# A change to a kernel

A Trainium2 kernel in Tile. Each change is traced through the code before it is run; then its result is given, and at the end why.

## The inputs

From the reference program:

~~~python
kernel_name = 'mk_prb_d1_jaxref_r4_e43d69'
_drawn_inputs = setup_inputs
def setup_inputs(seed: int=0):
    np.random.seed(seed)
    _w = jnp.asarray
    def _L0_attn_setup():
        import jax, jax.numpy as jnp
        import numpy as np
        import math
        D_MODEL = 256
        NUM_HEADS = 16
        D_HEAD = D_MODEL // NUM_HEADS
        N_FREQ = D_HEAD // 2 + 1
        COMPRESSION_RATIO = 0.5
        def _spectral_filter(t, mask):
            tf = jnp.fft.rfft(t, axis=-1)
            tf = tf * mask
            return jnp.fft.irfft(tf, n=t.shape[-1], axis=-1).astype(t.dtype)
        key = jax.random.key(seed)
        k_x, k_qkv, k_out, k_b, k_m = jax.random.split(key, 5)
        B, S = (2, 512)
        x = jax.random.normal(k_x, (B, S, D_MODEL), dtype=jnp.float32)
        w_qkv = jax.random.normal(k_qkv, (D_MODEL, 3 * D_MODEL), dtype=jnp.float32) / math.sqrt(D_MODEL)
        w_out = jax.random.normal(k_out, (D_MODEL, D_MODEL), dtype=jnp.float32) / math.sqrt(D_MODEL)
        b_out = jax.random.normal(k_b, (D_MODEL,), dtype=jnp.float32) * 0.01
        init_logit = math.log(COMPRESSION_RATIO / (1.0 - COMPRESSION_RATIO))
        mask_logits = init_logit + 0.1 * jax.random.normal(k_m, (N_FREQ,), dtype=jnp.float32)
        return {'x': x, 'w_qkv': w_qkv, 'w_out': w_out, 'b_out': b_out, 'mask_logits': mask_logits}
    _L0_attn_in = _L0_attn_setup()
    def _L0_ffn_setup():
        import jax, jax.numpy as jnp
        import numpy as np
        import math
        BETA = 0.9
        THRESHOLD = 1.0
        NUM_STEPS = 5
        ALPHA = 2.0
        @jax.custom_vjp
        def spike_fn(u):
            return (u > 0).astype(u.dtype)
        def _spike_fwd(u):
            return (spike_fn(u), u)
        def _spike_bwd(u, g):
            s = jnp.pi / 2.0 * ALPHA * u
            return (g * (ALPHA / 2.0) / (1.0 + s * s),)
        spike_fn.defvjp(_spike_fwd, _spike_bwd)
        key = jax.random.key(seed)
        k1, k2, k3 = jax.random.split(key, 3)
        n_embd = 256
        x = jax.random.normal(k1, (4, 512, n_embd), dtype=jnp.float32)
        W_fc = jax.random.normal(k2, (4 * n_embd, n_embd), dtype=jnp.float32) / math.sqrt(n_embd)
        W_proj = jax.random.normal(k3, (n_embd, 4 * n_embd), dtype=jnp.float32) / math.sqrt(4 * n_embd)
        return {'x': x, 'W_fc': W_fc, 'W_proj': W_proj}
    _L0_ffn_in = _L0_ffn_setup()
    _d = {'L0_attn_x': _L0_attn_in['x'], 'L0_attn_w_qkv': _L0_attn_in['w_qkv'], 'L0_attn_w_out': _L0_attn_in['w_out'], 'L0_attn_b_out': _L0_attn_in['b_out'], 'L0_attn_mask_logits': _L0_attn_in['mask_logits'], 'L0_ffn_W_fc': _L0_ffn_in['W_fc'], 'L0_ffn_W_proj': _L0_ffn_in['W_proj']}
    _x0 = _d['L0_attn_x']
    _d['L0_attn_x'] = jax.random.normal(jax.random.fold_in(jax.random.key(seed), 1), (2, 2048, 256), dtype=_x0.dtype)
    del _x0
    return _d
def setup_inputs(seed=0):
    import zlib
    import numpy as np
    out = dict(_drawn_inputs(seed))
    spreads = {}
    factors = {'L0_attn_b_out': 7.009, 'L0_attn_mask_logits': 35.705}
    for name, (base, spread) in spreads.items():
        noise = np.random.default_rng([zlib.crc32(name.encode()), seed]).standard_normal(out[name].shape)
        drawn = base * np.exp(spread * noise) if base else spread * noise
        out[name] = jnp.asarray(drawn.astype(out[name].dtype))
    for name, factor in factors.items():
        out[name] = (out[name] * factor).astype(out[name].dtype)
    return out
~~~

## The kernel

This version passes the check below.

~~~python
import math
from collections import deque
from contextlib import ExitStack, contextmanager, nullcontext
import numpy as np
import concourse.bass as bass
import concourse.tile as tile
from concourse import mybir
from concourse.bass import ds
from concourse.masks import make_identity
from concourse._compat import with_exitstack
F32 = mybir.dt.float32
FR = mybir.dt.float32r
I32 = mybir.dt.int32
AF = mybir.ActivationFunctionType
ALU = mybir.AluOpType
AX = mybir.AxisListType
B, S, D = 2, 2048, 256
H, DH = 16, 16
FF = 1024
P = 128
CH = 512
NCHB = S // CH
KT = S // P
NPR = H // 2
HS = S // 2
VW = 3 * DH
BETA, NSTEP = 0.9, 5
EPS = 1e-5
SHIFT = 30.0
PRO = ('0L 0t 0T w 1L', '0q 0Q 1t 0k 1T 0K w 0v 0V 2L 0n 0m w 1q 1Q 2t 1k 2T 1K w 1v 1V 3L 1n 1m w 2q 2Q 3t 2k 3T 2K w 2v 2V w 2n 2m 3k 3K w 3v 3V f 3m u 3q f f 3Q f f 3n f f f f')
RATE = 0.37
@with_exitstack
def block_kernel(ctx: ExitStack, tc: tile.TileContext, x, w_qkv, w_out, b_out, mask_logits, w_fc, w_proj, basis, out):
    nc = tc.nc
    PSUM = bass.MemoryType.PSUM
    xf = x.rearrange("b s d -> (b s) d")
    of = out.rearrange("b s d -> (b s) d")
    qd = tc.dram_tile([B, H, 2 * DH + 2, S], F32, name="qd")
    kd = tc.dram_tile([B, H, 2 * DH, S], F32, name="kd")
    vd = tc.dram_tile([B, NPR, P, KT * 2 * DH], F32, name="vd")
    ad = tc.dram_tile([B, H, S, DH], F32, name="ad")
    xd = tc.dram_tile([B * NCHB, P, 2 * CH], F32, name="xd")
    based = tc.dram_tile([B * S, D], F32, name="based")
    const = ctx.enter_context(tc.tile_pool(name="const", bufs=1))
    run = ctx.enter_context(ExitStack())
    fp = run.enter_context(tc.tile_pool(name="fp", bufs=1))
    ps_a = run.enter_context(tc.tile_pool(name="ps_a", bufs=1, space=PSUM))
    ps_f = run.enter_context(tc.tile_pool(name="ps_f", bufs=1, space=PSUM))
    qp = run.enter_context(tc.tile_pool(name="qp", bufs=2))
    def f32(ap):
        return ap.bitcast(F32)
    def copy(eng, dst, src):
        (nc.scalar.copy if eng is nc.scalar else eng.tensor_copy)(dst, src)
    def split(hi, lo, src, eng):
        copy(eng, hi, src)
        nc.vector.tensor_tensor(lo, src, f32(hi), ALU.subtract)
    def mm3(o, ah, al, bh, bl, first, last):
        nc.tensor.matmul(o, al, bh, start=first, stop=False)
        nc.tensor.matmul(o, ah, bl, start=False, stop=False)
        nc.tensor.matmul(o, ah, bh, start=False, stop=last)
    def bank_fill(name):
        return ps_f.tile([P, 512], F32, tag="f", name=name)
    wq_h = const.tile([P, 2, 3 * D], FR, tag="wq_h", name="wq_h")
    wq_l = const.tile([P, 2, 3 * D], FR, tag="wq_l", name="wq_l")
    wo_h = const.tile([P, 2, D], FR, tag="wo_h", name="wo_h")
    wo_l = const.tile([P, 2, D], FR, tag="wo_l", name="wo_l")
    fc_h = const.tile([P, 2, FF], FR, tag="fc_h", name="fc_h")
    fc_l = const.tile([P, 2, FF], FR, tag="fc_l", name="fc_l")
    pj_h = const.tile([P, 8, D], FR, tag="pj_h", name="pj_h")
    pj_l = const.tile([P, 8, D], FR, tag="pj_l", name="pj_l")
    bo = const.tile([P, D], F32, tag="bo", name="bo")
    near = const.tile([1, 1], I32, tag="near", name="near")
    km = const.tile([H, B], F32, tag="km", name="km")
    ok = const.tile([H, 2 * B + 2], F32, tag="ok", name="ok")
    nhalf = const.tile([P, 4], F32, tag="nhalf", name="nhalf")
    hones = const.tile([P, 2, H], FR, tag="hones", name="hones")
    kss = [const.tile([P, S], FR, tag=f"ks_{i}", name=f"ks_{i}") for i in range(2)]
    vps = [const.tile([P, KT * VW + DH], F32, tag=f"vp_{i}", name=f"vp_{i}") for i in range(2)]
    ident = const.tile([P, P], F32, tag="ident", name="ident")
    kmx = {}
    def load_x(c, wk, queue, bufs):
        t = wk.tile([P, 4, D], F32, tag="x", name=f"x_{c}", bufs=bufs)
        queue.dma_start(t, xf[c * CH:(c + 1) * CH, :].rearrange("(j p) d -> p j d", p=P))
        return t
    def project(c, xt, bank, ev, wk):
        b, cb = divmod(c, NCHB)
        cols = slice(cb * CH, (cb + 1) * CH)
        t_ = {}
        def norm():
            st = wk.tile([P, 4, 6], F32, tag="st", name=f"st_{c}")
            mv = wk.tile([P, 4, 2], F32, tag="mv", name=f"mv_{c}")
            for j in range(4):
                nc.vector.bn_stats(st[:, j, :], xt[:, j, :])
                nc.vector.bn_aggr(mv[:, j, :], st[:, j, :])
            ve = wk.tile([P, 4], F32, tag="ve", name=f"ve_{c}")
            nc.vector.tensor_scalar_add(ve, mv[:, :, 1], EPS)
            rs = wk.tile([P, 4], F32, tag="rs", name=f"rs_{c}")
            nc.gpsimd.tensor_tensor(rs, ve, nhalf, ALU.pow)
            t2 = wk.tile([P, 4], F32, tag="t2", name=f"t2_{c}")
            nc.vector.tensor_mul(t2, rs, rs)
            nc.vector.tensor_mul(t2, t2, ve)
            nc.vector.tensor_scalar(t2, t2, -0.5, 1.5, ALU.mult, ALU.add)
            nc.vector.tensor_mul(rs, rs, t2)
            t_["xn"] = wk.tile([P, 4, D], F32, tag="xn", name=f"xn_{c}")
            for j in range(4):
                nc.vector.tensor_scalar(t_["xn"][:, j, :], xt[:, j, :], mv[:, j, 0:1], rs[:, j:j + 1], ALU.subtract, ALU.mult)
        def turn(o):
            if o == 0:
                t_["xh"] = wk.tile([P, 2, CH], FR, tag="xh", name=f"xh_{c}")
                t_["xl"] = wk.tile([P, 2, CH], FR, tag="xl", name=f"xl_{c}")
            t = bank(f"xt_{c}_{o}")
            for j in range(4):
                nc.tensor.transpose(t[:, j * P:(j + 1) * P], t_["xn"][:, j, o * P:(o + 1) * P], ident)
            xT = xt[:, 2 * o:2 * o + 2, :]
            copy(ev, xT, t.rearrange("p (j d) -> p j d", j=2))
            split(t_["xh"][:, o, :], t_["xl"][:, o, :], xT.rearrange("p j d -> p (j d)"), nc.vector)
            if o == 1:
                nc.sync.dma_start(xd[c], xt.rearrange("p j d -> p (j d)"))
        def q_or_k(w, g):
            col = w * D + g * P
            t = bank(f"qk_{c}_{w}_{g}")
            for o in range(2):
                mm3(t, wq_h[:, o, col:col + P], wq_l[:, o, col:col + P], t_["xh"][:, o, :], t_["xl"][:, o, :], o == 0, o == 1)
            th = wk.tile([P, CH], FR, tag="qh", name=f"qh_{c}_{w}_{g}", bufs=2)
            tl = wk.tile([P, CH], FR, tag="ql", name=f"ql_{c}_{w}_{g}", bufs=2)
            split(th, tl, t, ev)
            dst = (qd, kd)[w][b, 8 * g:8 * g + 8]
            for n, part in enumerate((th, tl)):
                nc.sync.dma_start(dst[:, n * DH:(n + 1) * DH, cols], f32(part))
            sq = t_["sq", w, g] = wk.tile([P, CH], FR, tag=f"sq{2 * w * (ev is nc.scalar) + g}", name=f"sq_{c}_{w}_{g}", bufs=1)
            if ev is nc.scalar:
                nc.scalar.activation(sq, t, AF.Square)
            else:
                nc.vector.tensor_mul(sq, f32(th), f32(th))
        def values_of(u):
            if u == 0:
                t_["v"] = wk.tile([P, NPR, 4, 2 * DH], F32, tag="vst", name=f"vst_{c}")
            vst = t_["v"]
            t = bank(f"v_{c}_{u}").rearrange("p (j d) -> p j d", j=2)
            for j in range(2):
                r = (2 * u + j) * P
                for o in range(2):
                    mm3(t[:, j, :], t_["xh"][:, o, r:r + P], t_["xl"][:, o, r:r + P], wq_h[:, o, 2 * D:], wq_l[:, o, 2 * D:], o == 0, o == 1)
                copy(ev, vst[:, :, 2 * u + j, :], t[:, j, :].rearrange("p (r e) -> p r e", e=2 * DH))
            if u == 1:
                n = 4 * 2 * DH
                nc.sync.dma_start(vd[b, :, :, cb * n:(cb + 1) * n].rearrange("r p n -> p r n"), vst.rearrange("p r j n -> p r (j n)"))
        def norms(w):
            t = bank(f"nps_{c}_{w}")
            for g in range(2):
                nc.tensor.matmul(t[0:H, :], hones[:, g, :], t_["sq", w, g], start=g == 0, stop=g == 1)
            if w == 0:
                nq = wk.tile([H, CH], FR, tag="nq", name=f"nq_{c}", bufs=1)
                nc.vector.tensor_scalar_mul(nq, t[0:H, :], -0.505)
                nc.sync.dma_start(qd[b, :, 2 * DH, cols], f32(nq))
                return
            if cb == 0:
                kmx[b] = const.tile([H, NCHB], F32, tag=f"kmx_{b}", name=f"kmx_{b}")
            nc.vector.reduce_max(kmx[b][:, cb:cb + 1], t[0:H, :], axis=AX.X)
            if cb == NCHB - 1:
                nc.vector.reduce_max(km[:, b:b + 1], kmx[b], axis=AX.X)
                nc.vector.tensor_scalar_mul(km[:, b:b + 1], km[:, b:b + 1], -0.505)
                kr = wk.tile([H, CH], FR, tag="nq", name=f"kr_{b}", bufs=1)
                nc.vector.tensor_copy(kr, km[:, b:b + 1].to_broadcast((H, CH)))
                nc.sync.dma_start(qd[b, :, 2 * DH + 1, :].rearrange("h (g s) -> h g s", g=NCHB), f32(kr).unsqueeze(1).to_broadcast((H, NCHB, CH)))
        return {"L": norm, "t": lambda: turn(0), "T": lambda: turn(1),
                "q": lambda: q_or_k(0, 0), "Q": lambda: q_or_k(0, 1), "k": lambda: q_or_k(1, 0), "K": lambda: q_or_k(1, 1),
                "v": lambda: values_of(0), "V": lambda: values_of(1), "n": lambda: norms(0), "m": lambda: norms(1)}
    done = set()
    later = deque()
    def vector(n):
        while n and later:
            before = next(i for i in reversed(nc.cur_bb.bb.instructions) if i.engine == mybir.EngineType.DVE)
            try:
                with tc.issue_after(before):
                    next(later[0])
                n -= 1
            except StopIteration:
                later.popleft()
    def range_of(wk):
        for n in range(2 * B):
            b, half = divmod(n, 2)
            sh = wk.tile([H, HS], F32, tag=("x", "xn")[half], name=f"sh_{n}")
            nc.sync.dma_start(sh, qd[b, :, 2 * DH, half * HS:(half + 1) * HS])
            yield nc.vector.tensor_reduce(ok[:, n:n + 1], sh, axis=AX.X, op=ALU.min)
        qm, kn = ok[:, 2 * B:2 * B + 1], ok[:, 2 * B + 1:2 * B + 2]
        yield nc.vector.tensor_reduce(qm, ok[:, 0:2 * B], axis=AX.X, op=ALU.min)
        yield nc.vector.tensor_reduce(kn, km, axis=AX.X, op=ALU.min)
        yield nc.vector.tensor_tensor(qm, qm, kn, ALU.add)
        yield nc.vector.tensor_single_scalar(qm, qm, -SHIFT, op=ALU.is_ge)
        yield nc.vector.memset(kn, 1.0)
        t = bank_fill("near")
        nc.tensor.matmul(t[0:1, 0:1], qm, kn, start=True, stop=True)
        yield nc.vector.tensor_copy(near, t[0:1, 0:1])
    def ffn(c, bank, ev):
        xh = fp.tile([P, 2, CH], FR, tag="fxh", name=f"fxh_{c}")
        xl = fp.tile([P, 2, CH], FR, tag="fxl", name=f"fxl_{c}")
        for o in range(2):
            xT = fp.tile([P, CH], F32, tag="r", name=f"xT_{c}_{o}", bufs=2)
            nc.sync.dma_start(xT, xd[c, :, o * CH:(o + 1) * CH])
            split(xh[:, o, :], xl[:, o, :], xT, nc.vector)
        yield
        for u in range(2):
            row = c * CH + u * 256
            xu = fp.tile([P, 2, D], F32, tag="xb", name=f"xb_{c}_{u}", bufs=2)
            nc.sync.dma_start(xu, xf[row:row + 256, :].rearrange("(j p) d -> p j d", p=P))
            for j in range(2):
                nc.gpsimd.tensor_tensor(xu[:, j, :], xu[:, j, :], bo, ALU.add)
            t0 = u * 256
            hh = fp.tile([P, 8, 256], FR, tag="hh", name=f"hh_{c}_{u}")
            hl = fp.tile([P, 8, 256], FR, tag="hl", name=f"hl_{c}_{u}")
            for g in range(4):
                t = bank(f"h_{c}_{u}_{g}").rearrange("p (f t) -> p f t", f=2)
                for f in range(2):
                    col = (2 * g + f) * P
                    for o in range(2):
                        mm3(t[:, f, :], fc_h[:, o, col:col + P], fc_l[:, o, col:col + P],
                            xh[:, o, t0:t0 + 256], xl[:, o, t0:t0 + 256], o == 0, o == 1)
                r = fp.tile([P, 2, 256], F32, tag="r", name=f"r_{c}_{u}_{g}", bufs=2)
                if ev[1] is nc.scalar:
                    nc.scalar.activation(r, t, AF.Relu)
                else:
                    nc.vector.tensor_scalar_max(r, t, 0.0)
                nc.vector.tensor_mul(r, r, r)
                copy(ev[1], hh[:, 2 * g:2 * g + 2, :], r)
                nc.vector.tensor_tensor(hl[:, 2 * g:2 * g + 2, :], r, f32(hh[:, 2 * g:2 * g + 2, :]), ALU.subtract)
                yield
            t = bank(f"y_{c}_{u}").rearrange("p (j d) -> p j d", j=2)
            for j in range(2):
                for f in range(8):
                    mm3(t[:, j, :], hh[:, f, j * P:(j + 1) * P], hl[:, f, j * P:(j + 1) * P],
                        pj_h[:, f, :], pj_l[:, f, :], f == 0, f == 7)
                    if f in (3, 7) and (j, f) != (1, 7):
                        yield
            y = fp.tile([P, 2, D], F32, tag="y", name=f"y_{c}_{u}")
            nc.vector.tensor_copy(y, t)
            n = fp.tile([P, 2, D], F32, tag="n", name=f"n_{c}_{u}")
            cnt = fp.tile([P, 2, D], F32, tag="cnt", name=f"cnt_{c}_{u}")
            un = fp.tile([P, 2, D], F32, tag="un", name=f"un_{c}_{u}")
            def step(y=y, n=n, cnt=cnt, un=un):
                yield nc.vector.scalar_tensor_tensor(un, n, BETA, y, ALU.mult, ALU.subtract)
                yield nc.vector.scalar_tensor_tensor(n, n, -1.0, un, ALU.is_lt, ALU.add)
                yield nc.vector.scalar_tensor_tensor(cnt, n, -1.0, cnt, ALU.is_lt, ALU.add)
            def lif(u=u, row=row, y=y, n=n, cnt=cnt, xu=xu, step=step):
                yield nc.vector.tensor_scalar_mul(n, y, -1.0)
                yield nc.vector.tensor_single_scalar(cnt, n, -1.0, op=ALU.is_lt)
                for _ in range(1, NSTEP):
                    yield from step()
                yield nc.vector.scalar_tensor_tensor(xu, cnt, 1.0 / NSTEP, xu, ALU.mult, ALU.add)
                nc.sync.dma_start(based[row:row + 256, :].rearrange("(j p) d -> p j d", p=P), xu)
                if u == 1:
                    done.add(("ffn", c))
            later.append(lif())
            yield
    units = [(b, half, pr) for b in range(B) for half in range(2) for pr in range(NPR)]
    stacks = {}
    def load_unit(u):
        b, half, pr = units[u]
        qs = qp.tile([P, HS], FR, tag="qs", name=f"qs_{u}")
        ks, vp = kss[u % 2], vps[u % 2]
        for i in range(2):
            h, r = 2 * pr + i, 64 * i
            ks_, qs_, qh = f32(ks), f32(qs), qd[b, h, :, half * HS:(half + 1) * HS]
            nc.sync.dma_start(ks_[r:r + 2 * DH, :], kd[b, h])
            nc.sync.dma_start(ks_[r + 2 * DH:r + 3 * DH, :], kd[b, h, 0:DH])
            nc.sync.dma_start(qs_[r:r + DH, :], qh[0:DH])
            nc.sync.dma_start(qs_[r + DH:r + 3 * DH + 2, :], qh)
        nc.sync.dma_start(vp[:, 0:KT * VW].rearrange("p (k e) -> p k e", e=VW)[:, :, DH:], vd[b, pr].rearrange("p (k e) -> p k e", e=2 * DH))
        stacks[u] = (qs, ks, vp)
    with ExitStack() as pa:
        wp = pa.enter_context(tc.tile_pool(name="wp", bufs=1))
        ps_p = pa.enter_context(tc.tile_pool(name="ps_p", bufs=6, space=PSUM))
        def bank_pro(name):
            return ps_p.tile([P, 512], F32, tag="b", name=name)
        xp = pa.enter_context(tc.tile_pool(name="xp", bufs=2))
        mk = wp.tile([9, 1], F32, tag="mk", name="mk")
        with nc.allow_non_contiguous_dma(reason="a column of nine values"):
            nc.scalar.dma_start(mk, mask_logits.rearrange("(f o) -> f o", o=1))
        bas = wp.tile([P, 2 * P], F32, tag="bas", name="bas")
        nc.scalar.dma_start(bas, basis)
        xs = {0: load_x(0, xp, nc.sync, 3)}
        wqkv = wp.tile([P, 2, 3 * D], F32, tag="wqkv", name="wqkv")
        nc.sync.dma_start(wqkv, w_qkv.rearrange("(o p) c -> p o c", p=P))
        xs[1] = load_x(1, xp, nc.sync, 3)
        wfc = fp.tile([P, 8, D], F32, tag="hh", name="wfc")
        nc.sync.dma_start(wfc, w_fc.rearrange("(o p) d -> p o d", p=P))
        wpj = fp.tile([P, 2, FF], F32, tag="hl", name="wpj")
        nc.sync.dma_start(wpj, w_proj.rearrange("(o p) f -> p o f", p=P))
        for c in range(2, NCHB):
            xs[c] = load_x(c, xp, nc.sync, 3)
        nc.gpsimd.dma_start(bo, b_out.rearrange("(o c) -> o c", o=1).to_broadcast((P, D)))
        make_identity(nc, ident)
        nc.gpsimd.memset(nhalf, -0.5)
        ones_f = wp.tile([P, 2, H], F32, tag="ones_f", name="ones_f")
        nc.gpsimd.memset(ones_f, 1.0)
        for o in range(2):
            nc.gpsimd.affine_select(out=ones_f[:, o, :], in_=ones_f[:, o, :], compare_op=ALU.is_ge, fill=0.0,
                                    base=16 * 8 * o, channel_multiplier=1, pattern=[[-16, H]])
            nc.gpsimd.affine_select(out=ones_f[:, o, :], in_=ones_f[:, o, :], compare_op=ALU.is_ge, fill=0.0,
                                    base=15 - 16 * 8 * o, channel_multiplier=-1, pattern=[[16, H]])
        nc.vector.tensor_copy(hones, ones_f)
        nc.scalar.activation(mk, mk, AF.Exp, scale=-1.0)
        nc.vector.tensor_scalar_add(mk, mk, 1.0)
        nc.vector.reciprocal(mk, mk)
        cps = bank_pro("cps")
        nc.tensor.matmul(cps[:, 0:1], bas[0:9, P:], mk, start=True, stop=True)
        mb = wp.tile([P, P], F32, tag="mb", name="mb")
        mr = wp.tile([P, 1], F32, tag="mr", name="mr")
        nc.vector.tensor_copy(mr, cps[:, 0:1])
        nc.vector.tensor_scalar(mb, bas[:, 0:P], mr, 0.5, ALU.mult, ALU.mult)
        nc.tensor.matmul(cps[:, P:2 * P], mb, bas[:, 0:P], start=True, stop=True)
        cbd = wp.tile([P, P], F32, tag="cbd", name="cbd")
        nc.vector.tensor_copy(cbd, cps[:, P:2 * P])
        split(wq_h[:, :, 2 * D:], wq_l[:, :, 2 * D:], wqkv[:, :, 2 * D:], nc.scalar)
        wT = wp.tile([P, 2, 2 * D], F32, tag="wT", name="wT")
        tv = wT.rearrange("p a b -> p (a b)").rearrange("p (c o d) -> p c o d", c=4, o=2)
        for h in range(2):
            t = bank_pro(f"wt_{h}")
            for cb in range(2):
                for o in range(2):
                    nc.tensor.transpose(t[:, (2 * cb + o) * P:(2 * cb + o + 1) * P], wqkv[:, o, (2 * h + cb) * P:(2 * h + cb + 1) * P], ident)
            nc.scalar.copy(wT[:, h, :], t)
        for o in range(2):
            t = bank_pro(f"wf_{o}")
            for cb in range(4):
                nc.tensor.matmul(t[:, cb * P:(cb + 1) * P], tv[:, cb, o, :], cbd, start=True, stop=True)
            split(wq_h[:, o, 0:2 * D], wq_l[:, o, 0:2 * D], t, nc.scalar)
        def prepare():
            for o in range(2):
                for g in range(2):
                    t = bank_pro(f"fct_{o}_{g}")
                    for f in range(4):
                        nc.tensor.transpose(t[:, f * P:(f + 1) * P], wfc[:, 4 * g + f, o * P:(o + 1) * P], ident)
                    split(fc_h[:, o, g * 512:(g + 1) * 512], fc_l[:, o, g * 512:(g + 1) * 512], t, nc.scalar)
                    yield
            for g in range(4):
                t = bank_pro(f"pjt_{g}")
                for f in range(2):
                    for o in range(2):
                        nc.tensor.transpose(t[:, (2 * f + o) * P:(2 * f + o + 1) * P], wpj[:, o, (2 * g + f) * P:(2 * g + f + 1) * P], ident)
                split(pj_h[:, 2 * g:2 * g + 2, :], pj_l[:, 2 * g:2 * g + 2, :], t.rearrange("p (f d) -> p f d", f=2), nc.scalar)
                yield
        part = {c: project(c, xs[c], bank_pro, nc.scalar, xp) for c in range(NCHB)}
        use = [bank_pro, nc.scalar]
        first, weights = ffn(0, lambda name: use[0](name), use), prepare()
        def take(order):
            for k in order.split():
                if k == "u":
                    load_unit(0)
                elif k in "wf":
                    next(weights if k == "w" else first)
                else:
                    part[int(k[0])].pop(k[1])()
        take(PRO[0])
        for i in range(2):
            nc.gpsimd.memset(f32(kss[i]), 1.0)
            nc.gpsimd.memset(vps[i], 1.0)
        take(PRO[1])
        assert not any(part.values()) and next(weights, None) is None
        use[:] = [bank_fill, nc.vector]
    ps_s = run.enter_context(tc.tile_pool(name="ps_s", bufs=3, space=PSUM))
    def slot(name):
        return ps_s.tile([P, 2, 512], F32, tag="s", name=name)
    halves = []
    def bank_end(name):
        if not halves:
            t = slot(name)
            halves.extend([t[:, 1, :], t[:, 0, :]])
        return halves.pop()
    pp = run.enter_context(tc.tile_pool(name="pp", bufs=5))
    ap_ = run.enter_context(tc.tile_pool(name="ap", bufs=1))
    wk = run.enter_context(tc.tile_pool(name="wk", bufs=1))
    def project_late(c):
        xt = load_x(c, wk, nc.sync, 1)
        yield
        part = project(c, xt, bank_fill, nc.vector, wk)
        for k in "LtTqQnkKmvV":
            part[k]()
            yield
        if c == B * NCHB - 1:
            later.append(range_of(wk))
    parts = {}
    def outp(b, half, bank, tags):
        bts = {}
        def load(g):
            row = b * S + half * HS + g * 256
            bts[g] = fp.tile([P, 2, D], F32, tag=tags[g], name=f"bt_{b}_{half}_{g}")
            nc.sync.dma_start(bts[g], based[row:row + 256, :].rearrange("(j p) d -> p j d", p=P))
        ahead = len(set(tags))
        for g in range(ahead):
            load(g)
        yield
        def product(t, g, o):
            for j in range(2):
                r = (2 * g + j) * P
                ah, al = parts[b, half][o]
                mm3(t[:, j, :], ah[:, r:r + P], al[:, r:r + P], wo_h[:, o, :], wo_l[:, o, :], (o, j) == (0, 0), (o, j) == (1, 1))
        ts = {}
        if ahead == 4:
            for g in range(4):
                ts[g] = bank(f"o_{b}_{half}_{g}").rearrange("p (j d) -> p j d", j=2)
                product(ts[g], g, 0)
            yield
        for g in range(4):
            row = b * S + half * HS + g * 256
            bt = bts[g]
            if ahead == 4:
                t = ts[g]
            else:
                t = bank(f"o_{b}_{half}_{g}").rearrange("p (j d) -> p j d", j=2)
                product(t, g, 0)
            product(t, g, 1)
            nc.vector.tensor_tensor(bt, t, bt, ALU.add)
            nc.sync.dma_start(of[row:row + 256, :].rearrange("(j p) d -> p j d", p=P), bt)
            if g + ahead < 4:
                load(g + ahead)
            yield
    def normalise(b, half, o, at, lt):
        idx = (b * 2 + half) * 2 + o
        ah = ap_.tile([P, HS], FR, tag=f"ah_{o}", name=f"ah_{idx}")
        al = ap_.tile([P, HS], FR, tag=f"al_{o}", name=f"al_{idx}")
        parts.setdefault((b, half), []).append((ah, al))
        for g in range(4):
            c = slice(g * 256, (g + 1) * 256)
            if not ready(idx):
                yield nc.vector.reciprocal(lt[:, c], lt[:, c])
            yield nc.vector.tensor_mul(at[:, c], at[:, c], lt[:, c])
            yield nc.vector.tensor_copy(ah[:, c], at[:, c])
            yield nc.vector.tensor_tensor(al[:, c], at[:, c], f32(ah[:, c]), ALU.subtract)
        done.add(("norm", idx))
    def ready(idx):
        return idx == 7
    behind = []
    @contextmanager
    def in_order(main=True):
        with tc.issue_after(behind[0]) if behind else nullcontext():
            yield
        if main:
            behind[:] = [next(i for i in reversed(nc.cur_bb.bb.instructions) if i.engine == mybir.EngineType.PE)]
    pts = {}
    def scores(s):
        u, kt, c = s // 32, s // 2 % KT, s % 2
        qs, ks, _ = stacks[u]
        t = slot(f"sc_{s}")
        for i in range(2):
            r = 64 * i
            rows = slice(r, r + 3 * DH + 2)
            nc.tensor.matmul(t[:, i, :], ks[rows, kt * P:(kt + 1) * P], qs[rows, c * 512:(c + 1) * 512], start=True, stop=True)
        pt = pp.tile([P, 2, 512], F32, tag="p", name=f"p_{s}")
        nc.scalar.activation(pt, t, AF.Exp)
        pts[s] = pt
    accs = {}
    def values(g):
        u, kt = divmod(g, KT)
        if kt == 0:
            accs[u] = ps_a.tile([P, 512], F32, tag="acc", name=f"acc_{u}")
        vp = stacks[u][2]
        for q in (1, 2, 3, 0):
            c, i = divmod(q, 2)
            c0 = kt * VW + i * 2 * DH
            nc.tensor.matmul(accs[u][32 * q:32 * q + 32, :], vp[:, c0:c0 + 32], pts[2 * g + c][:, i, :],
                             start=kt == 0, stop=kt == KT - 1, tile_position=(0, 32 * q))
        del pts[2 * g], pts[2 * g + 1]
    tiles = {}
    def drain(u):
        b, half, pr = units[u]
        o, m = divmod(pr, 4)
        if m == 0:
            tiles[o] = (ap_.tile([P, HS], F32, tag="at", name=f"at_{u}"), ap_.tile([P, HS], F32, tag="lt", name=f"lt_{u}"))
        at, lt = tiles[o]
        osb = ap_.tile([P, 512], F32, tag="osb", name=f"osb_{u}")
        acc, orc, end = accs.pop(u), osb, u == len(units) - 1
        copy(nc.scalar if end else nc.vector, osb, acc)
        if ready(u // 4):
            orc = ap_.tile([P, 512], F32, tag="orc", name=f"orc_{u}")
            nc.vector.reciprocal(orc, acc if end else osb)
        for q in range(4):
            c, i = divmod(q, 2)
            rows, cols = slice(32 * m + 16 * i, 32 * m + 16 * i + 16), slice(c * 512, (c + 1) * 512)
            v0, l0 = 32 * q + 16 * (1 - i), 32 * q + 16 * i
            (nc.gpsimd if end else nc.sync).dma_start(at[rows, cols], osb[v0:v0 + 16, :])
            nc.sync.dma_start(lt[rows, cols], orc[l0:l0 + 16, :])
        if m == 3:
            later.append(normalise(b, half, o, at, lt))
    queue = [first, ffn(1, bank_fill, (None, nc.vector)), (0, 0), *[project_late(c) for c in range(NCHB, 2 * NCHB)], ffn(2, bank_fill, (None, nc.vector)), ffn(3, bank_fill, (None, nc.vector)), (0, 1),
             ffn(4, bank_fill, (None, nc.vector)), ffn(5, bank_fill, (None, nc.vector)), (1, 0), ffn(6, bank_fill, (None, nc.vector)), ffn(7, bank_fill, (None, nc.vector))]
    started, turn = {id(first)}, {}
    def start(i):
        if i < len(queue) and not isinstance(queue[i], tuple) and id(queue[i]) not in started:
            started.add(id(queue[i]))
            next(queue[i])
    def advance(period):
        while queue:
            at_ = 0
            if isinstance(queue[0], tuple):
                b, half = queue[0]
                i = b * 2 + half
                if {("norm", 2 * i), ("norm", 2 * i + 1), ("ffn", 2 * i), ("ffn", 2 * i + 1)} <= done:
                    queue[0] = outp(b, half, bank_fill, ("bt_0", "bt_1") * 2)
                    started.add(id(queue[0]))
                else:
                    at_ = 1
                    if at_ == len(queue):
                        return
            start(at_)
            j = at_ + 1
            if j < len(queue) and isinstance(queue[j], tuple):
                j += 1
            key = id(queue[at_])
            turn[key] = turn.get(key, 0) + 1
            if j < len(queue) and turn[key] >= (13 if "ffn" in queue[at_].__name__ else 5):
                start(j)
            try:
                next(queue[at_])
                return
            except StopIteration:
                queue.pop(at_)
    load_unit(1)
    wo = fp.tile([P, 2, D], F32, tag="bt_0", name="wo")
    nc.sync.dma_start(wo, w_out.rearrange("(o p) c -> p o c", p=P))
    split(wo_h, wo_l, wo, nc.vector)
    ns = 32 * len(units)
    npd = ns // 2
    turns = [[("s", s) for s in range(4)]]
    credit = 3.0
    for g in range(npd):
        first = g % KT == 0 and g
        credit += RATE
        turns.append([("s", 2 * g + 4), *[("f", g)] * bool(first), ("v", g), ("s", 2 * g + 5)])
        credit -= bool(first)
        while credit >= 1:
            credit -= 1
            turns[-1].append(("f", g))
    for what, n in (t for turn in turns for t in turn):
        if what == "s" and n < ns:
            with in_order():
                scores(n)
        elif what == "f":
            with in_order(False):
                advance(n)
        elif what == "v":
            with in_order():
                values(n)
            if n % KT == KT - 1:
                u = n // KT
                drain(u)
                if u + 2 < len(units):
                    load_unit(u + 2)
            vector(2)
            if n == npd - KT:
                vector(100)
                assert not queue
                last = outp(B - 1, 1, bank_end, ("y", "n", "cnt", "un"))
                next(last)
    next(last)
    while ("norm", 7) not in done:
        vector(1)
    for _ in last:
        pass
    vector(100)
    run.close()
    with tc.If(nc.values_load(near[0:1, 0:1]) < H):
        with ExitStack() as ge:
            gs = ge.enter_context(tc.tile_pool(name="gs", bufs=1))
            gp = ge.enter_context(tc.tile_pool(name="gp", bufs=1, space=PSUM))
            qf, kf = (t.rearrange("b h e s -> (b h) e s") for t in (qd, kd))
            vf, af = vd.rearrange("b r p n -> (b r) p n"), ad.rearrange("b h s e -> (b h) s e")
            with tc.For_i(0, B * NPR, 1) as r:
                vt = gs.tile([P, KT, 2 * DH], F32, tag="vt", name="g_v")
                nc.sync.dma_start(vt, vf[ds(r, 1)].rearrange("r p (k e) -> (r p) k e", e=2 * DH))
                for i in range(2):
                    qs = gs.tile([3 * DH, S], FR, tag="qs", name=f"g_q_{i}")
                    ks = gs.tile([3 * DH, S], FR, tag="ks", name=f"g_k_{i}")
                    for n, (a, c) in enumerate(((0, 0), (0, 1), (1, 0))):
                        rows = slice(n * DH, (n + 1) * DH)
                        nc.sync.dma_start(f32(qs)[rows, :], qf[ds(2 * r + i, 1), a * DH:(a + 1) * DH, :].rearrange("r e s -> (r e) s"))
                        nc.sync.dma_start(f32(ks)[rows, :], kf[ds(2 * r + i, 1), c * DH:(c + 1) * DH, :].rearrange("r e s -> (r e) s"))
                    for t in range(KT):
                        sc = gp.tile([P, S], F32, tag="sc", name=f"g_s_{i}_{t}")
                        for c in range(S // 512):
                            nc.tensor.matmul(sc[:, c * 512:(c + 1) * 512], qs[:, t * P:(t + 1) * P], ks[:, c * 512:(c + 1) * 512], start=True, stop=True)
                        m = gs.tile([P, 2], F32, tag="m", name=f"g_m_{i}_{t}")
                        nc.vector.reduce_max(m[:, 0:1], sc, axis=AX.X)
                        nc.vector.tensor_scalar_mul(m[:, 0:1], m[:, 0:1], -1.0)
                        pt = gs.tile([P, S], F32, tag="pt", name=f"g_p_{i}_{t}")
                        nc.scalar.activation(pt, sc, AF.Exp, bias=m[:, 0:1])
                        nc.vector.reduce_sum(m[:, 1:2], pt, axis=AX.X)
                        nc.vector.reciprocal(m[:, 1:2], m[:, 1:2])
                        pT = gs.tile([P, S], F32, tag="pT", name=f"g_pT_{i}_{t}")
                        for c in range(S // 512):
                            tr = gp.tile([P, 512], F32, tag="tr", name=f"g_tr_{i}_{t}_{c}")
                            for k in range(4):
                                nc.tensor.transpose(tr[:, k * P:(k + 1) * P], pt[:, (4 * c + k) * P:(4 * c + k + 1) * P], ident)
                            nc.vector.tensor_copy(pT[:, c * 512:(c + 1) * 512], tr)
                        o = gp.tile([P, DH], F32, tag="o", name=f"g_o_{i}_{t}")
                        for k in range(KT):
                            nc.tensor.matmul(o, pT[:, k * P:(k + 1) * P], vt[:, k, i * DH:(i + 1) * DH], start=k == 0, stop=k == KT - 1)
                        on = gs.tile([P, DH], F32, tag="on", name=f"g_on_{i}_{t}")
                        nc.vector.tensor_scalar_mul(on, o, m[:, 1:2])
                        nc.sync.dma_start(af[ds(2 * r + i, 1), t * P:(t + 1) * P, :].rearrange("r s e -> (r s) e"), on)
            for b in range(B):
                for t in range(KT):
                    rows = slice(b * S + t * P, b * S + (t + 1) * P)
                    an = gs.tile([P, H, DH], F32, tag="an", name=f"g_an_{b}_{t}")
                    nc.sync.dma_start(an, ad[b, :, t * P:(t + 1) * P, :].rearrange("h s e -> s h e"))
                    bt = gs.tile([P, D], F32, tag="bt", name=f"g_bt_{b}_{t}")
                    nc.sync.dma_start(bt, based[rows, :])
                    tr = gp.tile([P, 512], F32, tag="tr", name=f"g_at_{b}_{t}")
                    ah = gs.tile([P, 2, P], FR, tag="ah", name=f"g_ah_{b}_{t}")
                    al = gs.tile([P, 2, P], FR, tag="al", name=f"g_al_{b}_{t}")
                    for o in range(2):
                        nc.tensor.transpose(tr[:, o * P:(o + 1) * P], an.rearrange("p h e -> p (h e)")[:, o * P:(o + 1) * P], ident)
                    split(ah, al, tr[:, 0:2 * P].rearrange("p (o s) -> p o s", o=2), nc.vector)
                    op = gp.tile([P, D], F32, tag="o", name=f"g_op_{b}_{t}")
                    for o in range(2):
                        mm3(op, ah[:, o, :], al[:, o, :], wo_h[:, o, :], wo_l[:, o, :], o == 0, o == 1)
                    nc.vector.tensor_tensor(bt, op, bt, ALU.add)
                    nc.sync.dma_start(of[rows, :], bt)
_INS = ['L0_attn_x', 'L0_attn_w_qkv', 'L0_attn_w_out', 'L0_attn_b_out', 'L0_attn_mask_logits', 'L0_ffn_W_fc', 'L0_ffn_W_proj']
_OUT = ((B, S, D), 'float32')
def _basis():
    n = np.arange(DH)
    a = np.zeros((DH, DH))
    for r in range(9):
        a[r] = np.cos(2 * np.pi * r * n / DH) * math.sqrt((1 if r in (0, 8) else 2) / DH)
    for r in range(9, 16):
        a[r] = np.sin(2 * np.pi * (r - 8) * n / DH) * math.sqrt(2 / DH)
    out = np.zeros((DH, 8, 8, DH))
    for h in range(8):
        out[:, h, h, :] = a
    sel = np.zeros((P, P))
    for f in range(9):
        sel[f, 8 * f:8 * f + 8] = 1
        if 1 <= f <= 7:
            sel[f, 64 + 8 * f:72 + 8 * f] = 1
    return np.concatenate([out.reshape(P, P), sel], axis=1).astype(np.float32)
def kernel(**inputs):
    import concourse.bacc as _bacc
    from concourse.bass_utils import run_bass_kernel_spmd as _run
    nc = _bacc.Bacc("TRN2", target_bir_lowering=False, num_devices=1)
    arrays, args = {}, []
    for name in _INS:
        a = np.ascontiguousarray(inputs[name])
        arrays[f"in_{name}"] = a
        args.append(nc.dram_tensor(f"in_{name}", a.shape, mybir.dt.from_np(a.dtype), kind="ExternalInput").ap())
    arrays["basis"] = _basis()
    args.append(nc.dram_tensor("basis", (P, 2 * P), F32, kind="ExternalInput").ap())
    args.append(nc.dram_tensor("out_0", _OUT[0], mybir.dt.from_np(np.dtype(_OUT[1])), kind="ExternalOutput").ap())
    with tile.TileContext(nc) as tc:
        block_kernel(tc, *args)
    r = _run(nc, [arrays], core_ids=[0])
    return r.results[0]["out_0"]
~~~

## The check

Each version is built for the chip and then run in the instruction-level simulator with its race detector on. The run must end, and the outputs must be finite and agree with the reference within bounds. A version can fail by a data race, a semaphore race, a deadlock, NaN or inf, wrong values, a read of memory that it has not written, or a refusal by the build. The simulator fills memory that was never written with NaN and refuses most reads of bytes that still belong to an earlier tile. Tile gives a tile its slot at its first write; tiles of one tag take their slots in the order in which the code first writes them, while other ready work may be reordered; a deadlock over slots is found when the kernel is built.

## Change 1, to the kernel above

~~~diff
--- before.py
+++ after.py
@@ -380,38 +380,46 @@
         if c == B * NCHB - 1:
             later.append(range_of(wk))
     parts = {}
-    def outp(b, half, bank, tags):
-        bts = {}
+    def outp(b, half, bank, tags, ahead, add):
+        bts, ts = {}, {}
         def load(g):
             row = b * S + half * HS + g * 256
-            bts[g] = fp.tile([P, 2, D], F32, tag=tags[g], name=f"bt_{b}_{half}_{g}")
+            bts[g] = fp.tile([P, 2, D], F32, tag=tags[g], name=f"bt_{b}_{half}_{g}", bufs=2 if tags[g] == "r" else None)
             nc.sync.dma_start(bts[g], based[row:row + 256, :].rearrange("(j p) d -> p j d", p=P))
-        ahead = len(set(tags))
         for g in range(ahead):
             load(g)
         yield
-        def product(t, g, o):
+        def product(g, o):
+            if o == 0:
+                ts[g] = bank(f"o_{b}_{half}_{g}").rearrange("p (j d) -> p j d", j=2)
             for j in range(2):
                 r = (2 * g + j) * P
                 ah, al = parts[b, half][o]
-                mm3(t[:, j, :], ah[:, r:r + P], al[:, r:r + P], wo_h[:, o, :], wo_l[:, o, :], (o, j) == (0, 0), (o, j) == (1, 1))
-        ts = {}
-        if ahead == 4:
+                mm3(ts[g][:, j, :], ah[:, r:r + P], al[:, r:r + P], wo_h[:, o, :], wo_l[:, o, :], (o, j) == (0, 0), (o, j) == (1, 1))
+        def total(g):
+            row = b * S + half * HS + g * 256
+            if add is nc.gpsimd:
+                t = pp.tile([P, 2, D], F32, tag="p", name=f"oc_{b}_{half}_{g}")
+                nc.scalar.copy(t, ts[g])
+                nc.gpsimd.tensor_tensor(bts[g], t, bts[g], ALU.add)
+            else:
+                nc.vector.tensor_tensor(bts[g], ts[g], bts[g], ALU.add)
+            nc.sync.dma_start(of[row:row + 256, :].rearrange("(j p) d -> p j d", p=P), bts[g])
+        if add is None:
             for g in range(4):
-                ts[g] = bank(f"o_{b}_{half}_{g}").rearrange("p (j d) -> p j d", j=2)
-                product(ts[g], g, 0)
+                product(g, 0)
             yield
+            for g in range(5):
+                if g < 4:
+                    product(g, 1)
+                if g:
+                    total(g - 1)
+                yield
+            return
         for g in range(4):
-            row = b * S + half * HS + g * 256
-            bt = bts[g]
-            if ahead == 4:
-                t = ts[g]
-            else:
-                t = bank(f"o_{b}_{half}_{g}").rearrange("p (j d) -> p j d", j=2)
-                product(t, g, 0)
-            product(t, g, 1)
-            nc.vector.tensor_tensor(bt, t, bt, ALU.add)
-            nc.sync.dma_start(of[row:row + 256, :].rearrange("(j p) d -> p j d", p=P), bt)
+            product(g, 0)
+            product(g, 1)
+            total(g)
             if g + ahead < 4:
                 load(g + ahead)
             yield
@@ -425,7 +433,10 @@
             if not ready(idx):
                 yield nc.vector.reciprocal(lt[:, c], lt[:, c])
             yield nc.vector.tensor_mul(at[:, c], at[:, c], lt[:, c])
-            yield nc.vector.tensor_copy(ah[:, c], at[:, c])
+            if ready(idx):
+                nc.scalar.copy(ah[:, c], at[:, c])
+            else:
+                yield nc.vector.tensor_copy(ah[:, c], at[:, c])
             yield nc.vector.tensor_tensor(al[:, c], at[:, c], f32(ah[:, c]), ALU.subtract)
         done.add(("norm", idx))
     def ready(idx):
@@ -478,12 +489,12 @@
             c, i = divmod(q, 2)
             rows, cols = slice(32 * m + 16 * i, 32 * m + 16 * i + 16), slice(c * 512, (c + 1) * 512)
             v0, l0 = 32 * q + 16 * (1 - i), 32 * q + 16 * i
-            (nc.gpsimd if end else nc.sync).dma_start(at[rows, cols], osb[v0:v0 + 16, :])
+            (nc.scalar if end else nc.sync).dma_start(at[rows, cols], osb[v0:v0 + 16, :])
             nc.sync.dma_start(lt[rows, cols], orc[l0:l0 + 16, :])
         if m == 3:
             later.append(normalise(b, half, o, at, lt))
     queue = [first, ffn(1, bank_fill, (None, nc.vector)), (0, 0), *[project_late(c) for c in range(NCHB, 2 * NCHB)], ffn(2, bank_fill, (None, nc.vector)), ffn(3, bank_fill, (None, nc.vector)), (0, 1),
-             ffn(4, bank_fill, (None, nc.vector)), ffn(5, bank_fill, (None, nc.vector)), (1, 0), ffn(6, bank_fill, (None, nc.vector)), ffn(7, bank_fill, (None, nc.vector))]
+             ffn(4, bank_fill, (None, nc.vector)), ffn(5, bank_fill, (None, nc.vector)), ffn(6, bank_fill, (None, nc.vector)), ffn(7, bank_fill, (None, nc.vector))]
     started, turn = {id(first)}, {}
     def start(i):
         if i < len(queue) and not isinstance(queue[i], tuple) and id(queue[i]) not in started:
@@ -496,7 +507,7 @@
                 b, half = queue[0]
                 i = b * 2 + half
                 if {("norm", 2 * i), ("norm", 2 * i + 1), ("ffn", 2 * i), ("ffn", 2 * i + 1)} <= done:
-                    queue[0] = outp(b, half, bank_fill, ("bt_0", "bt_1") * 2)
+                    queue[0] = outp(b, half, bank_fill, ("bt_0", "bt_1") * 2, 2, nc.vector)
                     started.add(id(queue[0]))
                 else:
                     at_ = 1
@@ -546,18 +557,24 @@
                 drain(u)
                 if u + 2 < len(units):
                     load_unit(u + 2)
-            vector(2)
+            if n < npd - 1:
+                vector(2)
             if n == npd - KT:
                 vector(100)
                 assert not queue
-                last = outp(B - 1, 1, bank_end, ("y", "n", "cnt", "un"))
-                next(last)
+                ends = [outp(B - 1, 0, bank_end, ("bt_0", "bt_1", "r", "r"), 4, nc.gpsimd), outp(B - 1, 1, bank_end, ("y", "n", "cnt", "un"), 4, None)]
+                for e in ends:
+                    next(e)
+    for _ in ends[0]:
+        pass
+    last, sums = ends[1], later.pop()
+    assert not [None for g in later for _ in g]
     next(last)
-    while ("norm", 7) not in done:
-        vector(1)
-    for _ in last:
-        pass
-    vector(100)
+    for g in range(4):
+        next(sums)
+        next(sums)
+        next(last)
+    next(last)
     run.close()
     with tc.If(nc.values_load(near[0:1, 0:1]) < H):
         with ExitStack() as ge:
~~~

### Trace

1. The hunks, in order.
 - `outp` gains `ahead` and `add`. Tiles `bts` may now use tag "r" with `bufs=2`. `product` allocates the bank itself. `total` adds on DVE, or by a ScalarE copy into a `pp` tile of tag "p" plus a GpSimd add. With `add is None`, all four o=0 products come first, then five further yields.
 - `normalise` for idx 7 copies `ah` on ScalarE without a yield.
 - `drain` issues the last unit's `at` DMAs from `nc.scalar`.
 - `queue` loses the tuple `(1, 0)`.
 - The `outp` call in `advance` passes `2, nc.vector`.
 - The tail skips `vector(2)` at n=511, creates two `outp` generators at n=496, runs `ends[0]` after the main loop, then interleaves `sums` with `last`.

2. Operands of `total`. `nc.scalar.copy(t, ts[g])` reads PSUM, and `nc.gpsimd.tensor_tensor(bts[g], t, bts[g], ALU.add)` has `t` in `pp` and `bts` in `fp`, both SBUF. The Trainium skill's page on PSUM says GpSimd cannot access PSUM; no GpSimd operand here is in it. The tile is 2 KiB in a 4 KiB "p" slot, and "r" is already [P, 2, 256] F32 with two slots. No growth, and the operands are legal.

3. Counts in the tail. idx 7 is `ready`, so each g of `normalise` yields twice (mul, subtract), 8 in all. The loop takes two per g, so 8. In `last`, the calls are: the loads at n=496, one `next` for the o=0 products, four in the loop (g=0..3), one final for g=4, which does `total(3)`. In trip g, `product(g, 1)` reads columns g*256 to g*256+255 of `ah`/`al`, which are written in the same trip just before. `later.pop()` takes the generator that `drain(31)` appended at n=511, not yet advanced, since `vector(2)` is skipped there. These counts agree.

4. PSUM banks in the tail. `bank_end` takes two halves per slot of tag "s" (3 slots). `ends[0]` uses two slots, `last` two more; the fourth reuses a slot from before, whose readers do not depend on the fourth. All of them are first written after `sc_1023`, as code order within the tag requires. Taken by themselves these slots close.

5. Moved read: who holds `ah`/`al` for (1, 0)? Question: are those bytes still those of (1, 0) when `ends[0]` reads them? `normalise` has `ah = ap_.tile([P, HS], FR, tag=f"ah_{o}", name=f"ah_{idx}")`, and `ap_` is `bufs=1`. The tag contains only o. idx 4 (b=1, half=0, o=0) and idx 6 (b=1, half=1, o=0) therefore share one slot, `ah_0`; likewise `al_0`, and idx 5 with idx 7 in `ah_1`/`al_1`.

6. When each is traced. idx = u//4 at m == 3: idx 4 is appended by `drain(19)` at n=319, idx 5 by `drain(23)` at n=383, idx 6 by `drain(27)` at n=447, idx 7 by `drain(31)` at n=511. Before the change the queue entry `(1, 0)` could start once norms 4 and 5 and ffn 4 and 5 were done, giving it the stretch from roughly n=393 to n=447 to read `ah_4` before idx 6 writes. Now its products are traced only in `for _ in ends[0]`, after n=511. idx 6 is traced through `vector(2)` from n=447 on and is complete at the latest by `vector(100)` at n=496. So in code order: write `ah_4`, write `ah_6`, read `ah_4`.

7. What the slot rule makes of that. A tile is released when all its accessors are finished, and the products of `ends[0]` are accessors of `ah_4`. The first write of `ah_6`, `nc.vector.tensor_copy(ah[:, c], at[:, c])` for idx 6, must wait for those matmuls. Question: could the scheduler simply run the matmuls early, since other ready work may be reordered? Their operands `ah_4`, `al_4`, `ah_5`, `al_5`, `wo_h` are ready early, but their output is tag "s", whose tiles are first written in code order. They must come after `sc_1023`.

8. Can `sc_1023` be reached while `ah_6` is blocked?
 - idx 6 reads `tiles[1]`... unit 24 has pr=0, so o=0; its `at_24` and `lt_24` use tags "at" and "lt" with one slot each. They cannot be released until idx 6's last multiply and subtract, which come after the blocked copy.
 - Unit 28 has pr=4, m=0, so `drain(28)` makes `at_28` under the same tag. Its first write, the DMA from `osb_28`, waits for `at_24`.
 - `osb_28` (tag "osb", one slot) then stays held, so `copy(..., osb, acc)` for unit 29 cannot write `osb_29`.
 - `acc_29` (ps_a, one slot) is therefore not released, and `acc_30`, first written by `values(480)`, cannot get its slot.
 - `scores` and `values` are chained by `in_order` on the PE, so scores traced after `values(480)` wait; `sc_1023` is traced in the turn of g=509. It is never issued.

9. The cycle: `ah_6` copy → release of `ah_4` → `ends[0]` matmuls → slot after `sc_1023` → `values(480)` → `acc_29` → `osb_29` → `osb_28` DMA → `at_24` release → `ah_6` copy. Question: does an alternative order of DVE work break it? The drain copies are not tied behind `vector`'s chain, but the blocked edges are slot releases, so no order on DVE removes them. The cycle does not break.

10. A correction to the phrase in step 8: `at_24` belongs to `tiles[0]`; the tag "at" does not carry o, so the conclusion is unaffected. The second pair, idx 5 against idx 7, raises no cycle of its own: idx 7 is pulled from `sums` after `ends[0]` is traced.

11. Remaining places. `based` rows for (1, 0) are written by ffn 4 and 5, finished before `assert not queue` and `vector(100)`. "bt_0"/"bt_1" were last used by (0, 1), completed in the queue; "r" by ffn 7. The ScalarE DMAs of the last `drain` are ordinary copies from SBUF to SBUF. No earlier fault appears.

12. Weighing. The single slot of `ah_0`/`al_0` is asked to hold idx 4 past idx 6's writes, and the only way to free it lies behind score slots that need idx 6 finished. This holds on every schedule, and would be met while Tile allots slots at the build, before any value is computed. The expectation is a slot deadlock.

Verdict before the run: it deadlocks (chance of passing: 4 in 100).

### Result

The version deadlocked.

~~~text
DeadlockException: Deadlock detected!
Tile ah_6_10985 (needed by I-11003, InstTensorCopy from kernel.py::439) is waiting for a slot of tag 'ah_0' of pool 'ap' (bufs=1); all of that tag's slots are held by ah_4_8052.
Tile at_28_11285 (needed by I-11291, InstDMACopy from kernel.py::492) is waiting for a slot of tag 'at' of pool 'ap' (bufs=1); all of that tag's slots are held by at_24_9833.
Tile lt_28_11286 (needed by I-11292, InstDMACopy from kernel.py::493) is waiting for a slot of tag 'lt' of pool 'ap' (bufs=1); all of that tag's slots are held by lt_24_9834.
Tile osb_29_11550 (needed by I-11551, InstTensorCopy from kernel.py::53) is waiting for a slot of tag 'osb' of pool 'ap' (bufs=1); all of that tag's slots are held by osb_28_11287.
Tile acc_30_11582 (needed by I-11583, InstMatmult from kernel.py::472) is waiting for a slot of tag 'acc' of pool 'ps_a' (bufs=1); all of that tag's slots are held by acc_29_11321.
If the tiles on a line above must be live at the same time, raise bufs= for their tag or give some of them another tag.
  line 666, in kernel: with tile.TileContext(nc) as tc:
~~~

## Trying a fix

Steps 5 to 9 found this: `ah_6` waits for `ah_4` in `ah_0` (bufs=1), and at_28, osb_29 and acc_30 wait behind it. Idx 6 needs storage apart from idx 4's; `wk`'s idle 4096-byte "xh" and "xl" supply it where doubled tags would likely overflow SBUF.

~~~diff
--- before.py
+++ after.py
@@ -426,6 +426,7 @@
     def normalise(b, half, o, at, lt):
         idx = (b * 2 + half) * 2 + o
-        ah = ap_.tile([P, HS], FR, tag=f"ah_{o}", name=f"ah_{idx}")
-        al = ap_.tile([P, HS], FR, tag=f"al_{o}", name=f"al_{idx}")
+        pool, th, tl = (wk, "xh", "xl") if idx == 6 else (ap_, f"ah_{o}", f"al_{o}")
+        ah = pool.tile([P, HS], FR, tag=th, name=f"ah_{idx}")
+        al = pool.tile([P, HS], FR, tag=tl, name=f"al_{idx}")
         parts.setdefault((b, half), []).append((ah, al))
         for g in range(4):
~~~

`ah_6` and `al_6` now wait only for the last `project_late` tiles, long finished, so at_24 and lt_24 release and the drains proceed. [P, HS] equals [P, 2, CH] in bytes, so space does not grow. Idx 7 still reuses idx 5's slots, but is written after `ends[0]` in code and nothing that `ends[0]` needs waits for it. A later fault in the new tail that the deadlock hid is the remaining risk. Chance of passing: 87 in 100.

The patched version passed the check.

The run confirms that separate storage for idx 6 closes the deadlock; the patched version was not run on a chip. The patch cures the fault and keeps the whole change. It leaves one wait of the change in place: `ah_7` and `al_7` still wait in `ah_1` and `al_1` for the products of `ends[0]`. Tags "x" and "xn" of `wk` would be another place for those two. The overflow from doubled tags, called likely, was not tested.

## Why change 1 failed

Tile keeps a slot with its tile until the tile's accessors finish; the message prints which tile holds each slot. The check's text adds that tiles of one tag are first written in code order. The message does not print why the first tile stays held; the tag "s" link is inferred from the code. In the kernel before the change, `(1, 0)` sat in `queue` before `ffn(6, ...)`, used `bank_fill`, and had to be finished before `assert not queue`.

On a chip. The build stops while the instructions are being ordered, so no program exists and nothing reaches a chip.

The trace in hindsight. The forecast before the change was run was right. Steps 5 to 9 decided it; the trace leaves out only the parallel `lt_28` wait. Step 8 is false in "idx 6 reads `tiles[1]`": unit 24 has pr = 0, so o = 0 and the entry is `tiles[0]`; step 10 corrects it, and the "at" tag carries no o. The counts hold on recount: drains at n = 319, 383, 447 and 511, `values(480)` for unit 30, `sc_1023` in the turn of g = 509, eight yields for idx 7. The deadlock agrees with step 9. The patched version passed with idx 5 and idx 7 still sharing slots, as step 10 expected.

To carry over. When a change postpones the readers of a tile, check which later tile of the same tag needs its slot and is written before them (with one slot, the next tile of the tag), and whether the postponed readers need resources that only that later tile's work can free.
